# Graph network forward pass with convolution, attention and edge-feature layers

A Trainium2 kernel in raw Bass, and a series of changes to it. Each change is traced through the code, then its result is given.

The kernel runs stages one after another; `stage_edges` builds, for each of 25 blocks of 125 destination nodes, adjacency counts, masks and summed edge features. For each pair of 125-edge groups in a block's window, the sync engine loads `ea`, the scalar and vector engines split it into `f_hilo` and `f_low`, and the tensor engine computes `mlp` in PSUM bank 7. The vector engine makes the one-hot tables `dst_hot` and `src_hot`; 25 chunk matmuls for each half accumulate counts, and the `esum` matmuls accumulate `r_hi` and `r_lo`. After a window the scalar and vector engines copy PSUM into `a_out` and `e_out`, and gpsimd stores these and `m_out` to DRAM. Counting semaphores, some with starting increments given by the tensor engine, order the reuse of these buffers.

## The inputs

The reference program's inputs, by name, type and shape:

~~~text
x: float32 [3125, 256]
src: int32 [50000]
dst: int32 [50000]
edge_attr_64: float32 [50000, 64]
L0_gnn_W1: float32 [256, 256]
L0_gnn_b1: float32 [256]
L0_gnn_W2: float32 [256, 256]
L0_gnn_b2: float32 [256]
L0_gnn_W3: float32 [256, 256]
L0_gnn_b3: float32 [256]
L1_gnn_Wv: float32 [256, 256]
L1_gnn_bv: float32 [256]
L1_gnn_wq: float32 [256]
L1_gnn_bq: float32 []
L1_gnn_wk: float32 [256]
L1_gnn_bk: float32 []
L2_gnn_eps: float32 []
L2_gnn_ee_w1: float32 [64, 256]
L2_gnn_ee_b1: float32 [256]
L2_gnn_ee_w2: float32 [256, 256]
L2_gnn_ee_b2: float32 [256]
L2_gnn_w1: float32 [256, 1024]
L2_gnn_b1: float32 [1024]
L2_gnn_g1: float32 [1024]
L2_gnn_be1: float32 [1024]
L2_gnn_w2: float32 [1024, 1024]
L2_gnn_b2: float32 [1024]
L2_gnn_g2: float32 [1024]
L2_gnn_be2: float32 [1024]
L2_gnn_w3: float32 [1024, 256]
L2_gnn_b3: float32 [256]
L2_gnn_bn_g: float32 [256]
L2_gnn_bn_b: float32 [256]
L3_gnn_W1: float32 [256, 256]
L3_gnn_a1_src: float32 [256]
L3_gnn_a1_dst: float32 [256]
L3_gnn_b1: float32 [256]
L3_gnn_W2: float32 [256, 256]
L3_gnn_a2_src: float32 [256]
L3_gnn_a2_dst: float32 [256]
L3_gnn_b2: float32 [256]
~~~

## The kernel

This version passes the check below. Parts that the changes do not touch are left out, as marked.

~~~python
import numpy as np
from contextlib import ExitStack
import concourse.bass as bass
from concourse import mybir
F32 = mybir.dt.float32
F16 = mybir.dt.float16
BF16 = mybir.dt.bfloat16
I32 = mybir.dt.int32
ALU = mybir.AluOpType
ACT = mybir.ActivationFunctionType
AX = mybir.AxisListType
N, D, E, EDIM, HID = 3125, 256, 50000, 64, 1024
P = 125
NB = N // P
NPAIR = E // (2 * P)
PAD = 128
LO = 2048.0
BIG = 1e30
LN_EPS = 1e-5
SLOPE = 0.2
GB = 5
NG = NB // GB
CENTER = 1562
TAKEN = []
class Core:
    pass
def sb_of(nc, ctx):
    return lambda name, shape, dt: ctx.enter_context(nc.sbuf_tensor(name, shape, dt))
def sem_of(nc, ctx):
    def sem(name):
        TAKEN.append(nc.alloc_semaphore(name))
        return TAKEN[-1]
    return sem
def recycle(nc):
    nc.clear_and_free_semaphores(TAKEN)
    TAKEN.clear()
    nc.all_engine_barrier()
def row_bcast(vec, parts, n):
    return bass.AP(vec.tensor, vec.offset, [[0, parts], [1, n]])
def stage_windows(nc, k, dst):
    with ExitStack() as ctx:
        sb, sem = sb_of(nc, ctx), sem_of(nc, ctx)
        H = NPAIR // 2
# ... lines 44 to 58 left out
        with nc.Block() as block:
            @block.sync
            def _(sp):
                sp.dma_start(pairs_i[:], dst.rearrange("(p a e) -> p a e", a=2, e=2 * P)).then_inc(s_in, 16)
                sp.wait_ge(s_win, 1)
                sp.dma_start(k.windows_dram, lohi_i[:]).then_inc(s_out, 16)
                sp.wait_ge(s_out, 16)
                sp.dma_start(k.windows[:], k.windows_dram.rearrange("b s -> (b s)")[None, :]).then_inc(s_out, 16)
                sp.wait_ge(s_out, 32)
            @block.gpsimd
            def _(pool):
                pool.memset(k.src_iota[:], 9999.0)
                pool.drain()
                pool.iota(k.src_iota[:, :, 0:P], pattern=[[P, NB], [1, P]], base=-CENTER, channel_multiplier=0,
                          allow_small_or_imprecise_dtypes=True)
                pool.iota(k.dst_iota[:], pattern=[[1, P]], base=0, channel_multiplier=0,
                          allow_small_or_imprecise_dtypes=True)
                pool.iota(blk_lo[:], pattern=[[0, 1]], base=0, channel_multiplier=P,
                          allow_small_or_imprecise_dtypes=True)
                pool.iota(blk_hi[:], pattern=[[0, 1]], base=P, channel_multiplier=P,
                          allow_small_or_imprecise_dtypes=True)
                pool.iota(pair_id[:], pattern=[[1, 2], [2, H]], base=1, channel_multiplier=0,
                          allow_small_or_imprecise_dtypes=True)
                pool.memset(k.ident[:], 0.0)
                pool.drain()
                pool.affine_select(out=k.ident[:], in_=k.ident[:], compare_op=ALU.not_equal, fill=1.0, base=0,
                                   pattern=[[-1, 128]], channel_multiplier=1)
                pool.drain().then_inc(s_tab, 1)
            @block.vector
            def _(dve):
                dve.memset(ones[:], 1.0)
                dve.wait_ge(s_in, 16)
                dve.tensor_copy(pairs[:], pairs_i[:])
                dve.drain()
                dve.tensor_reduce(ext[:, 0:2], pairs[:], AX.X, ALU.min)
                dve.tensor_reduce(ext[:, 2:4], pairs[:], AX.X, ALU.max)
                dve.wait_ge(s_tab, 1)
                dve.tensor_copy(k.ident16[:], k.ident[0:P, 0:P])
                dve.drain()
                for s in range(4):
                    dve.tensor_scalar(diag[:, s, :], k.ident[0:H, 0:H], ext[:, s:s + 1], None, ALU.mult)
                dve.drain().then_inc(s_diag, 1)
                dve.wait_ge(s_row, 1)
                dve.tensor_scalar(meets[:], rows[:, 2:4, :], blk_lo[:, 0:1], None, ALU.is_ge)
                dve.drain()
                dve.scalar_tensor_tensor(meets[:], rows[:, 0:2, :], blk_hi[:, 0:1], meets[:], ALU.is_lt, ALU.mult)
                dve.drain()
                dve.scalar_tensor_tensor(cand[:, 0], pair_id[:], float(NPAIR + 1), meets[:], ALU.subtract, ALU.mult)
                dve.tensor_tensor(cand[:, 1], pair_id[:], meets[:], ALU.mult)
                dve.drain()
                dve.tensor_reduce(lohi[:, 0:1], cand[:, 0], AX.XY, ALU.min)
                dve.tensor_reduce(lohi[:, 1:2], cand[:, 1], AX.XY, ALU.max)
                dve.drain()
                dve.tensor_scalar(lohi[:, 0:1], lohi[:, 0:1], float(NPAIR), float(NPAIR - 1), ALU.add, ALU.min)
                dve.drain()
                dve.scalar_tensor_tensor(lohi[:, 1:2], lohi[:, 0:1], 1.0, lohi[:, 1:2], ALU.add, ALU.max)
                dve.drain()
                dve.tensor_copy(lohi_i[:], lohi[:])
                dve.drain().then_inc(s_win, 1)
            @block.tensor
            def _(pe):
                pe.wait_ge(s_diag, 1)
                for s in range(4):
                    mm = pe.matmul(rows[:, s, :], ones[:, :], diag[:, s, :], start=(s == 0), stop=True,
                                   skip_group_check=True)
                mm.then_inc(s_row, 1)
def stage_edges(nc, k, srcT, dstT, eaT, ee_w1, ee_b1):
    SCALE = 16.0
    B_HI, B_LO = EDIM, 96
    with ExitStack() as ctx:
        sb, sem = sb_of(nc, ctx), sem_of(nc, ctx)
        ids_i = sb("ids_i", [P, 2, 2 * NPAIR], I32)
        src_f = sb("src_f", [P, 2 * NPAIR], F32)
        dst_f = sb("dst_f", [P, 2 * NPAIR], F32)
        dst_blk = sb("dst_blk", [P, P], F16)
        src_hot = sb("src_hot", [P, 2, NB, PAD], F16)
        dst_hot = sb("dst_hot", [P, 2, P], F16)
        ea = sb("ea", [128, 2, P], F32)
        f_hilo = sb("f_hilo", [128, 2, P], F16)
        f_low = sb("f_low", [B_LO + 1, 2, P], F16)
        w_in = sb("w_in_e", [128, 2, D], F32)
        w_hi = sb("w_hi_e", [128, D], F16)
        w_low = sb("w_low_e", [128, D], F16)
        r_hi = sb("r_hi", [P, 2, D + 1], F16)
        r_lo = sb("r_lo", [P, 2, D], F16)
        zero = sb("zero_e", [P, 512], F16)
        a_out = sb("a_out", [128, N], F16)
        m_out = sb("m_out", [128, N], BF16)
        e_out = sb("e_out", [P, D], F32)
        s_ids, s_w, s_set, s_store, s_mstore = (sem(x) for x in ("e_ids", "e_w", "e_set", "e_store", "e_mstore"))
        s_ea, s_fhi, s_flo, s_mlp, s_rhi, s_rlo, s_hot, s_acc, s_evac, s_free, s_masks, s_mfree = (sem(x) for x in (
            "e_ea", "e_fhi", "e_flo", "e_mlp", "e_rhi", "e_rlo", "e_hot", "e_acc", "e_evac", "e_free", "e_masks",
            "e_mfree"))
        s_used = [sem("e_used0"), sem("e_used1")]
        mlp = k.ps[0:P, 7, :].rearrange("p (i f) -> p i f", i=2)
        esum = k.ps[0:P, 6, 128:128 + D + 1]
        def chunk(c):
            return k.ps[:, c // 4, (c % 4) * P:(c % 4 + 1) * P]
        def window(eng, b):
            at2 = b * 2
            lo_at = k.windows[0:1, at2:at2 + 1] if isinstance(b, int) else k.windows[0:1, bass.ds(at2, 1)]
            hi_at = k.windows[0:1, at2 + 1:at2 + 2] if isinstance(b, int) else k.windows[0:1, bass.ds(at2 + 1, 1)]
            lo = eng.value_load(lo_at, min_val=0, max_val=NPAIR - 1)
            hi = eng.value_load(hi_at, min_val=1, max_val=NPAIR)
            return lo, hi
        def dram(t, b):
            return t[b] if isinstance(b, int) else t[bass.ds(b, 1)].rearrange("a p n -> (a p) n")
        with nc.Block() as block:
            @block.sync
            def _(sp):
                sp.dma_start(ids_i[:, 0], srcT).then_inc(s_ids, 16)
                sp.dma_start(ids_i[:, 1], dstT).then_inc(s_ids, 16)
                for half in range(2):
                    sp.dma_start(w_in[half * EDIM:(half + 1) * EDIM, 0, :], ee_w1).then_inc(s_w, 16)
                sp.wait_ge(s_set, 1)
                for row in (B_HI, B_LO):
                    sp.dma_start(w_in[row:row + 1, 1, :], ee_b1[None, :]).then_inc(s_w, 16)
                done = sp.alloc_register("sp_pairs")
                sp.reg_mov(done, 0)
                with sp.Fori(0, NB) as b:
                    lo, hi = window(sp, b)
                    with sp.Fori(lo, hi) as j:
                        t = sp.snap(done)
                        sp.wait_ge(s_flo, t + 1)
                        sp.wait_ge(s_fhi, t * 2 + 2)
                        for half in range(2):
                            sp.dma_start(ea[half * EDIM:(half + 1) * EDIM].rearrange("p i e -> p (i e)"),
                                         eaT[:, bass.ds(j * (2 * P), 2 * P)]).then_inc(s_ea, 16)
                        sp.reg_add(done, done, 1)
            @block.gpsimd
            def _(pool):
                with pool.Fori(0, NB) as b:
                    pool.wait_ge(s_evac, b * 2 + 4)
                    pool.drain()
                    pool.dma_start(dram(k.a_dram, b), a_out[:]).then_inc(s_store, 16)
                    pool.dma_start(dram(k.e_dram, b), e_out[:]).then_inc(s_store, 16)
                    pool.wait_ge(s_store, b * 32 + 32)
                    pool.sem_inc(s_free, 1)
                    pool.wait_ge(s_masks, b + 1)
                    pool.drain()
                    pool.dma_start(dram(k.m_dram, b), m_out[:]).then_inc(s_mstore, 16)
                    pool.wait_ge(s_mstore, b * 16 + 16)
                    pool.sem_inc(s_mfree, 1)
            @block.vector
            def _(dve):
                dve.memset(w_in[EDIM:128, 1, :], 0.0)
                dve.drain().then_inc(s_set, 1)
                dve.memset(zero[:], 0.0)
                dve.memset(r_hi[:, :, D:D + 1], 1.0)
                dve.memset(f_low[B_HI:B_LO], 1.0)
                dve.memset(f_low[B_LO:B_LO + 1], 1.0 / LO)
                dve.tensor_scalar(dst_blk[:], k.dst_iota[0:P], float(-CENTER), None, ALU.add)
                dve.wait_ge(s_ids, 32)
                dve.tensor_scalar(src_f[:], ids_i[:, 0], float(-CENTER), None, ALU.add)
                dve.tensor_scalar(dst_f[:], ids_i[:, 1], float(-CENTER), None, ALU.add)
                dve.wait_ge(s_w, 64)
                dve.tensor_copy(w_hi[:], w_in[:, 0, :])
                dve.tensor_scalar(w_in[EDIM:128, 1, :], w_in[EDIM:128, 1, :], SCALE, None, ALU.mult)
                dve.drain()
                dve.tensor_tensor(w_in[0:EDIM, 0, :], w_in[0:EDIM, 0, :], w_hi[0:EDIM], ALU.subtract)
                dve.tensor_copy(w_low[EDIM:128], w_in[EDIM:128, 1, :])
                dve.drain()
                dve.tensor_scalar(w_low[0:EDIM], w_in[0:EDIM, 0, :], LO, None, ALU.mult)
                dve.tensor_tensor(w_in[B_LO:B_LO + 1, 1, :], w_in[B_LO:B_LO + 1, 1, :], w_low[B_LO:B_LO + 1], ALU.subtract)
                dve.drain()
                dve.tensor_scalar(w_low[B_LO:B_LO + 1], w_in[B_LO:B_LO + 1, 1, :], LO, None, ALU.mult)
                dve.drain().then_inc(s_set, 1)
                done = dve.alloc_register("dve_pairs")
                dve.reg_mov(done, 0)
                def masks(b):
                    dve.wait_ge(s_evac, b * 2 + 4)
                    dve.wait_ge(s_mfree, b + 1)
                    dve.tensor_scalar(m_out[:], a_out[:], 0.0, -BIG, ALU.is_equal, ALU.mult)
                    dve.drain().then_inc(s_masks, 1)
                def body(b, first=False):
                    lo, hi = window(dve, b)
                    with dve.Fori(lo, hi) as j:
                        t = dve.snap(done)
                        dve.wait_ge(s_fhi, t * 2 + 4)
                        dve.scalar_tensor_tensor(f_hilo[EDIM:128], ea[EDIM:128], SCALE, f_hilo[EDIM:128], ALU.mult,
                                                 ALU.subtract).then_inc(s_flo, 1)
                        for i in range(2):
                            dve.wait_ge(s_acc, t * 2 + (i + 1))
                            dve.tensor_scalar(dst_hot[:, i, :], dst_blk[:], dst_f[:, bass.ds(j * 2 + i, 1)], None, ALU.is_equal)
                            dve.wait_ge(s_used[i], t + 1)
                            dve.tensor_scalar(src_hot[:, i], k.src_iota[0:P], src_f[:, bass.ds(j * 2 + i, 1)], None,
                                              ALU.is_equal).then_inc(s_hot, 1)
                        dve.wait_ge(s_rhi, t + 1)
                        dve.scalar_tensor_tensor(r_lo[:], mlp[:], 0.0, r_hi[:, :, 0:D], ALU.max,
                                                 ALU.subtract).then_inc(s_rlo, 1)
                        dve.reg_add(done, done, 1)
                    dve.tensor_scalar(dst_blk[:], dst_blk[:], float(P), None, ALU.add)
                    if not first:
                        masks(b - 1)
                    dve.wait_ge(s_free, b + 1)
                    t = dve.snap(done)
                    dve.wait_ge(s_acc, t * 2 + 2)
                    dve.tensor_copy(a_out[:, 16 * P:24 * P].rearrange("p (k n) -> p k n", k=2), k.ps[:, 4:6, 0:4 * P])
                    dve.tensor_copy(a_out[:, 24 * P:], chunk(24))
                    dve.tensor_copy(col(k.deg, b), esum[:, D:D + 1])
                    dve.tensor_scalar(e_out[:], esum[:, 0:D], 1.0 / SCALE, None, ALU.mult)
                    dve.drain().then_inc(s_evac, 1)
                body(0, first=True)
                with dve.Fori(1, NB) as b:
                    body(b)
                masks(NB - 1)
            @block.scalar
            def _(act):
                act.preload_act_table(ACT.Relu)
                act.wait_ge(s_set, 2)
                done = act.alloc_register("act_pairs")
                act.reg_mov(done, 0)
                def body(b, first=False):
                    lo, hi = window(act, b)
                    with act.Fori(lo, hi) as j:
                        t = act.snap(done)
                        act.wait_ge(s_ea, t * 32 + 32)
                        act.wait_ge(s_mlp, t * 2 + 2)
                        act.activation(f_hilo[:], ea[:], ACT.Copy, scale=SCALE).then_inc(s_fhi, 1)
                        act.activation(f_low[0:EDIM], ea[0:EDIM], ACT.Copy, scale=SCALE / LO).then_inc(s_fhi, 1)
                        act.wait_ge(s_acc, t * 2 + 2)
                        act.wait_ge(s_mlp, t * 2 + 4)
                        act.activation(r_hi[:, :, 0:D], mlp[:], ACT.Relu).then_inc(s_rhi, 1)
                        act.reg_add(done, done, 1)
                    if not first:
                        act.wait_ge(s_masks, b)
                    act.wait_ge(s_free, b + 1)
                    t = act.snap(done)
                    act.wait_ge(s_acc, t * 2 + 2)
                    act.copy(a_out[:, 0:16 * P].rearrange("p (k n) -> p k n", k=4), k.ps[:, 0:4, 0:4 * P])
                    act.drain().then_inc(s_evac, 1)
                body(0, first=True)
                with act.Fori(1, NB) as b:
                    body(b)
            @block.tensor
            def _(pe):
                pe.sem_inc(s_mlp, 2)
                pe.sem_inc(s_acc, 2)
                pe.sem_inc(s_evac, 2)
                pe.sem_inc(s_flo, 1)
                pe.sem_inc(s_fhi, 2)
                pe.sem_inc(s_free, 1)
                pe.sem_inc(s_mfree, 1)
                pe.sem_inc(s_used[0], 1)
                pe.sem_inc(s_used[1], 1)
                pe.wait_ge(s_set, 2)
                done = pe.alloc_register("pe_pairs")
                pe.reg_mov(done, 0)
                with pe.Fori(0, NB) as b:
                    lo, hi = window(pe, b)
                    pe.wait_ge(s_evac, b * 2 + 2)
                    for bank in range(7):
                        pe.matmul(k.ps[:, bank, :], zero[:, 0:128], zero[:], start=True, stop=True,
                                  skip_group_check=True)
                    with pe.Fori(lo, hi) as j:
                        t = pe.snap(done)
                        pe.wait_ge(s_flo, t + 2)
                        for i in range(2):
                            pe.matmul(mlp[:, i], f_hilo[:, i, :], w_hi[:], start=True, stop=False,
                                      skip_group_check=True)
                            pe.matmul(mlp[:, i], f_low[:, i, :], w_low[0:B_LO + 1], start=False, stop=True,
                                      skip_group_check=True).then_inc(s_mlp, 1)
                        for i in range(2):
                            pe.wait_ge(s_hot, t * 2 + (i + 1))
                            for c in range(NB):
                                mm = pe.matmul(chunk(c), src_hot[:, i, c, :], dst_hot[:, i, :], start=False, stop=False,
                                               skip_group_check=True)
                            mm.then_inc(s_used[i], 1)
                        pe.wait_ge(s_rlo, t + 1)
                        for i in range(2):
                            pe.matmul(esum, dst_hot[:, i, :], r_hi[:, i, :], start=False, stop=False,
                                      skip_group_check=True)
                            pe.matmul(esum[:, 0:D], dst_hot[:, i, :], r_lo[:, i, :], start=False, stop=False,
                                      skip_group_check=True).then_inc(s_acc, 1)
                        pe.reg_add(done, done, 1)
def in_steps(eng, step, tail):
    for i in range(GB):
        step(i, i)
    with eng.Fori(1, NG) as it:
        for i in range(GB):
            step(it * GB + i, i)
    for i in range(tail):
        step(NB + i, i)
def at(s, lag, first=0):
    return not isinstance(s, int) or first <= s - lag < NB
def slot(s, lag, i):
    return (i - lag) % GB
BANK3 = (0, 1, 0, 1, 2)
def split(dve, hi, lo, x2048):
    dve.tensor_scalar(hi, x2048, 1.0 / LO, None, ALU.mult)
    dve.drain()
    return dve.scalar_tensor_tensor(lo, hi, -LO, x2048, ALU.mult, ALU.add)
def stage_first_split(nc, k, x, parts):
    with ExitStack() as ctx:
# ... lines 353 to 355 left out
        with nc.Block() as block:
            @block.sync
            def _(sp):
                sp.dma_start(k.xs[:], x.rearrange("(b p) d -> p b d", p=P)).then_inc(s_x, 16)
            @block.scalar
            def _(act):
                act.wait_ge(s_deg, 1)
                act.activation(k.dinv[:], k.deg1[:], ACT.Sqrt).then_inc(s_root, 1)
            @block.vector
            def _(dve):
                dve.tensor_scalar(k.deg1[:], k.deg[:], 1.0, None, ALU.add).then_inc(s_deg, 1)
                dve.wait_ge(s_root, 1)
                dve.reciprocal(k.dinv[:], k.dinv[:])
                dve.drain()
                dve.tensor_scalar(k.dinv_lo[:], k.dinv[:], LO, None, ALU.mult)
                dve.wait_ge(s_x, 16)
                dve.drain()
                with dve.Fori(0, NB) as b:
                    dve.tensor_scalar(g[:, 0, :], k.xs[:, bass.ds(b, 1), :].rearrange("p a d -> p (a d)"),
                                      k.dinv_lo[:, bass.ds(b, 1)], None, ALU.mult)
                    dve.drain()
                    out = parts[:, bass.ds(b, 1), :].rearrange("p a d -> p (a d)")
                    split(dve, out[:, 0:D], out[:, D:2 * D], g[:, 0, :])
                    dve.drain()
def blk(t, b):
    if isinstance(b, int):
        return t[:, b, :]
    return t[:, bass.ds(b, 1), :].rearrange("p a n -> p (a n)")
def col(t, b):
    return t[:, b:b + 1] if isinstance(b, int) else t[:, bass.ds(b, 1)]
def stage_aggregate(nc, k, name, parts, finish, w, bias, out_parts=None, rb1=None, eps=None):
    gin = finish == "gin"
    with ExitStack() as ctx:
        sb0, sem0 = sb_of(nc, ctx), sem_of(nc, ctx)
        sb = lambda n, s, d: sb0(f"{name}_{n}", s, d)
        sem = lambda n: sem0(f"{name}_{n}")
        a_ring = sb("a_ring", [128, GB, N], F16)
        wt = sb("w", [128, 2, D], F32)
        brow = sb("bias", [P, D], F32)
# ... lines 395 to 413 left out
        with nc.Block() as block:
            @block.sync
            def _(sp):
                sp.dma_start(wt[:], w.rearrange("(h p) n -> p h n", h=2)).then_inc(s_w, 16)
                sp.dma_start(brow[:], row_bcast(bias, P, D)).then_inc(s_w, 16)
                if gin:
                    sp.dma_start(rb1row[:], row_bcast(rb1, P, D)).then_inc(s_w, 16)
                    sp.dma_start(eps1[:], row_bcast(eps, P, 1)).then_inc(s_w, 16)
                for i in range(GB):
                    sp.dma_start(a_ring[:, i, :], k.a_dram[i]).then_inc(s_a[i], 16)
                    if gin:
                        sp.dma_start(e_in[:, i, :], k.e_dram[i]).then_inc(s_e[i], 16)
                with sp.Fori(1, NG) as it:
                    for i in range(GB):
                        b = it * GB + i
                        sp.wait_ge(s_agg, it * GB + (i - GB + 1))
                        sp.dma_start(a_ring[:, i, :], k.a_dram[bass.ds(b, 1)].rearrange("a p n -> (a p) n")).then_inc(s_a[i], 16)
                        if gin:
                            sp.wait_ge(s_er, it * GB + (i - GB + 1))
                            sp.dma_start(e_in[:, i, :], k.e_dram[bass.ds(b, 1)].rearrange("a p n -> (a p) n")).then_inc(s_e[i], 16)
            @block.tensor
            def _(pe):
                pe.wait_ge(s_w, 16 * nw)
                def step(s, i, it=None):
                    if at(s, 0):
                        pe.wait_ge(s_a[i], 16 if it is None else it * 16 + 16)
                        bank = BANK3[i]
                        for c in range(NB):
                            pe.matmul(k.ps[0:P, bank, :], a_ring[0:P, i, c * P:(c + 1) * P], parts[:, c, :],
                                      start=(c == 0), stop=False)
                        pe.matmul(k.ps[0:P, bank, :], k.ident16[:], blk(parts, s), start=False,
                                  stop=True).then_inc(s_agg, 1)
                    if at(s, 1):
# ... lines 447 to 470 left out
            def _(act):
                def step(s, i):
                    if at(s, 0):
                        act.wait_ge(s_agg, s + 1)
                        act.mul(z_lo[:, i, :], k.ps[0:P, BANK3[i], D:2 * D], 1.0 / LO).then_inc(s_zlo, 1)
                    if at(s, 1):
                        act.wait_ge(s_tr, s)
                        if not isinstance(s, int) or s >= GB + 1:
                            act.wait_ge(s_y, s - GB)
                        act.copy(zt[:, slot(s, 1, i)], ps_t).then_inc(s_zt, 1)
                in_steps(act, step, 1)
            @block.vector
# ... lines 483 to 528 left out
def stage_project(nc, k, name, source, norm, w=None, bias=None, wq=None, wk=None, bq=None, bk=None, parts=None):
    project = w is not None
    with ExitStack() as ctx:
# ... lines 532 to 549 left out
        with nc.Block() as block:
            @block.sync
            def _(sp):
                if project:
                    sp.dma_start(wt[:], w.rearrange("(h p) n -> p h n", h=2)).then_inc(s_w, 16)
                    sp.dma_start(wqk[:, 0, :], row_bcast(wq, P, D)).then_inc(s_w, 16)
                    sp.dma_start(wqk[:, 1, :], row_bcast(wk, P, D)).then_inc(s_w, 16)
                    if bias is not None:
                        sp.dma_start(brow[:], row_bcast(bias, P, D)).then_inc(s_w, 16)
                    if bq is not None:
                        sp.dma_start(bqk[:, 0:1], row_bcast(bq, P, 1)).then_inc(s_w, 16)
                        sp.dma_start(bqk[:, 1:2], row_bcast(bk, P, 1)).then_inc(s_w, 16)
            @block.scalar
            def _(act):
                if norm:
                    act.wait_ge(s_var, 1)
                    act.activation(k.rstd[:], k.rstd[:], ACT.Sqrt).then_inc(s_root, 1)
                if not project:
                    return
                def step(s, i):
                    act.wait_ge(s_tr, s + 1)
                    act.copy(xt[:, i], ps_t[BANK3[i]]).then_inc(s_xt, 1)
                in_steps(act, step, 0)
            @block.tensor
            def _(pe):
                if not project:
                    return
                pe.wait_ge(s_w, 16 * loads)
                def step(s, i):
                    if at(s, 0):
                        pe.wait_ge(s_x, s + 1)
                        for h in range(2):
                            tr = pe.transpose(ps_t[BANK3[i]][:, h, :], xin[:, i, h * 128:(h + 1) * 128],
                                              k.ident[0:P, 0:P])
                        tr.then_inc(s_tr, 1)
                    if at(s, 1):
                        j = slot(s, 1, i)
                        pe.wait_ge(s_xt, s)
                        if not isinstance(s, int) or s >= 3:
                            pe.wait_ge(s_h, s - 2)
                        for h in range(2):
                            mm = pe.matmul(ps_y[BANK3[j]], xt[:, j, h, :], wt[:, h, :], start=(h == 0), stop=(h == 1))
                        mm.then_inc(s_y, 1)
                in_steps(pe, step, 1)
# ... lines 594 to 646 left out
def stage_attention(nc, k, name, finish, bias=None):
    GW = GB * P
    AHEAD = 20
    E_SLOTS, P_SLOTS = 2, 3
    with ExitStack() as ctx:
# ... lines 652 to 674 left out
        def spread(r):
            return (k.ps[0:P, 5 + 2 * r, 0:4 * P].rearrange("p (j n) -> p j n", j=4),
                    k.ps[0:P, 6, r * P:(r + 1) * P])
        def piece(dram, g, n):
            src = dram[g * GB:(g + 1) * GB] if isinstance(g, int) else dram[bass.ds(g * GB, GB)]
            return src.rearrange("b p n -> p b n")[:, :, n * GB * P:(n + 1) * GB * P]
        def chunk(tile, c):
            return tile[0:P, c // GB, :, (c % GB) * P:(c % GB + 1) * P]
        def e_slot(c):
            return c % E_SLOTS if c < NB - 1 else E_SLOTS
        def p_slot(c):
            return c % P_SLOTS if c < NB - 1 else P_SLOTS
        def maxima(c):
            return range(NB * c // AHEAD, NB * (c + 1) // AHEAD) if c < AHEAD else ()
# ... lines 689 to 693 left out
        with nc.Block() as block:
            @block.sync
            def _(sp):
                if bias is not None:
                    sp.dma_start(brow[:], row_bcast(bias, P, D)).then_inc(s_w, 16)
                for n in range(NG):
                    sp.dma_start(masks[:, n], piece(k.m_dram, 0, n)).then_inc(s_mask[n], 16)
                for n in range(NG):
                    sp.dma_start(counts[:, n], piece(k.a_dram, 0, n)).then_inc(s_cnt[n], 16)
                for n in range(NG):
                    sp.wait_ge(s_max, GB * (n + 1))
                    sp.dma_start(masks[:, n], piece(k.m_dram, 1, n)).then_inc(s_mask[n], 16)
                def body(g, last_mask):
                    for n in range(NG):
                        if not last_mask:
                            sp.wait_ge(s_max, g * NB + (NB + GB * (n + 1)))
                            sp.dma_start(masks[:, n], piece(k.m_dram, g + 2, n)).then_inc(s_mask[n], 16)
                        sp.wait_ge(s_p, g * NB + GB * (n + 1))
                        sp.dma_start(counts[:, n], piece(k.a_dram, g + 1, n)).then_inc(s_cnt[n], 16)
                with sp.Fori(0, NG - 2) as g:
                    body(g, False)
                body(NG - 2, True)
            @block.scalar
            def _(act):
                act.preload_act_table(ACT.Exp)
                def body(g, first, last):
                    act.wait_ge(s_bc, g + 1)
                    if not first:
                        act.wait_ge(s_e, g * NB)
                    for r in range(2):
                        many, one = spread(r)
                        act.copy(rrow[:, r, 0:4, :], many)
                        act.copy(rrow[:, r, 4, :], one)
                    act.drain().then_inc(s_r, 1)
                    for c in range(NB):
                        if not (first and c < E_SLOTS):
                            act.wait_ge(s_x, g * NB + (c - E_SLOTS + 1))
                        m = e_slot(c)
                        act.activation(e[:, m, 0, :], rrow[:, 0].rearrange("p j n -> p (j n)"), ACT.Exp,
                                       bias=k.q[:, c:c + 1])
                        act.activation(e[:, m, 1, :], rrow[:, 1].rearrange("p j n -> p (j n)"), ACT.Exp,
                                       bias=k.q_slope[:, c:c + 1]).then_inc(s_e, 1)
                groups(act, body)
            @block.vector
            def _(dve):
# ... lines 739 to 743 left out
                def greatest(g, c):
# ... lines 745 to 748 left out
                    else:
                        dve.wait_ge(s_max, g * NB + c)
                        dve.scalar_tensor_tensor(qmax[:], chunk(masks, c), k.q[:, c:c + 1], qmax[:], ALU.add,
                                                 ALU.max).then_inc(s_max, 1)
                def of_group(tile, g):
                    return tile[:, g * GB:(g + 1) * GB] if isinstance(g, int) else tile[:, bass.ds(g * GB, GB)]
                def limits(g):
# ... lines 756 to 797 left out
                def body(g, first, last):
                    for c in range(NB):
# ... lines 800 to 803 left out
                        dve.tensor_tensor(x[:].rearrange("p j n -> p (j n)"), e[:, m, 0, :], e[:, m, 1, :],
                                          ALU.max).then_inc(s_x, 1)
                        if not last:
                            for n in maxima(c):
# ... lines 808 to 865 left out
def stage_mlp(nc, k, w):
    KH = HID // 128
    with ExitStack() as ctx:
# ... lines 869 to 898 left out
        with nc.Block() as block:
            @block.sync
            def _(sp):
                sp.dma_start(w1[:], w["w1"].rearrange("(c p) n -> p c n", p=128)).then_inc(s_w, 16)
                sp.dma_start(w2[:], w["w2"].rearrange("(c p) n -> p c n", p=128)).then_inc(s_w, 16)
                sp.dma_start(w3[:], w["w3"].rearrange("(c p) n -> p c n", p=128)).then_inc(s_w, 16)
                for n, v in enumerate(("b1", "b2")):
                    sp.dma_start(rows[:, n, :], row_bcast(w[v], P, HID)).then_inc(s_w, 16)
                for n, v in enumerate(("b3", "bn_g", "bn_b")):
                    sp.dma_start(rows3[:, n, :], row_bcast(w[v], P, D)).then_inc(s_w, 16)
                for n, v in enumerate(("g1", "be1", "g2", "be2")):
                    with nc.allow_non_contiguous_dma(reason="4 vectors of 1024"):
                        sp.dma_start(cols[:, n, :], w[v].rearrange("(c p) -> p c", p=128)).then_inc(s_w, 16)
# ... lines 912 to 918 left out
            def _(pe):
                pe.wait_ge(s_w, 16 * 12)
                def turn_input(b):
# ... lines 922 to 924 left out
                    tr.then_inc(s_tr0, 1)
                def first(b, begin=False):
                    pe.wait_ge(s_ht, b + 1)
                    if not begin:
# ... lines 929 to 934 left out
                def turn(l, b):
                    pe.wait_ge(s_un[l], b + 1)
                    for c in range(KH):
                        tr = pe.transpose(ps_u[:, c // 4, c % 4, :], un[:, l, c * 128:(c + 1) * 128], k.ident[0:P, 0:P])
                        if c % 4 == 3:
                            tr.then_inc(s_tr[l], 1)
                def second(b, n, bring_in=False):
                    for c in range(KH):
                        if n == 0:
# ... lines 944 to 978 left out
            def _(act):
                act.preload_act_table(ACT.Sqrt)
                act.wait_ge(s_w, 16 * 12)
                def head(b):
                    act.wait_ge(s_tr0, b + 1)
                    act.copy(ht[:], ps_h).then_inc(s_ht, 1)
                def root(l, b):
                    act.wait_ge(s_var[l], b + 1)
                    act.activation(rs[:, l, 0:1], rs[:, l, 0:1], ACT.Sqrt).then_inc(s_root[l], 1)
                def hidden(l, b):
                    root(l, b)
                    act.wait_ge(s_scale[l], b + 1)
                    act.activation(un[:, l, :], u[:, l, :], ACT.Identity, bias=rs[:, l, 1:2],
                                   scale=rs[:, l, 0:1]).then_inc(s_un[l], 1)
                def turned(l, b):
                    for c in range(KH):
                        if c % 4 == 0:
                            act.wait_ge(s_tr[l], b * 2 + (c // 4 + 1))
                        act.activation(ut[:, l, c, :], ps_u[:, c // 4, c % 4, :], ACT.Relu,
                                       bias=cols[:, 2 * l + 1, c:c + 1],
                                       scale=cols[:, 2 * l, c:c + 1]).then_inc(s_ut[l], 1)
                def before():
                    head(0)
# ... lines 1002 to 1022 left out
            def _(dve):
                dve.wait_ge(s_w, 16 * 12)
                def scales(l, b):
# ... lines 1026 to 1030 left out
                    dve.drain()
                def hidden(l, b, begin=False):
                    dve.wait_ge(s_mm[l], b * (l + 1) + (l + 1))
                    if not begin:
# ... lines 1035 to 1042 left out
                    dve.scalar_tensor_tensor(rs[:, l, 1:2], mv[:, l, 0:1], -1.0, rs[:, l, 0:1], ALU.mult,
                                             ALU.mult).then_inc(s_scale[l], 1)
                def bring(b, begin=False):
                    if not begin:
                        dve.wait_ge(s_tr0, b)
                    dve.tensor_scalar(hin[:], blk(k.y, b), 1.0, None, ALU.mult).then_inc(s_in, 1)
                def out(b):
# ... lines 1050 to 1062 left out
                    dve.drain()
                    dve.scalar_tensor_tensor(blk(k.xs, b), r3[:], 0.0, blk(k.xs, b), ALU.max, ALU.add)
                    dve.drain()
                    dve.bn_stats(blk(k.stats, b), blk(k.xs, b))
# ... lines 1067 to 1079 left out
def stage_add_loops(nc, k):
    with ExitStack() as ctx:
        sb, sem = sb_of(nc, ctx), sem_of(nc, ctx)
        diag = sb("loops", [P, NB, P], F16)
        open_ = sb("loops_open", [P, NB, P], BF16)
        s_in, s_add, s_out = sem("l_in"), sem("l_add"), sem("l_out")
        with nc.Block() as block:
            @block.sync
            def _(sp):
                for b in range(NB):
                    sp.dma_start(diag[:, b, :], k.a_dram[b, 0:P, b * P:(b + 1) * P]).then_inc(s_in, 16)
                    sp.dma_start(open_[:, b, :], k.m_dram[b, 0:P, b * P:(b + 1) * P]).then_inc(s_in, 16)
                sp.wait_ge(s_add, 1)
                for b in range(NB):
                    sp.dma_start(k.a_dram[b, 0:P, b * P:(b + 1) * P], diag[:, b, :]).then_inc(s_out, 16)
                    sp.dma_start(k.m_dram[b, 0:P, b * P:(b + 1) * P], open_[:, b, :]).then_inc(s_out, 16)
                sp.wait_ge(s_out, 32 * NB)
            @block.vector
            def _(dve):
                dve.wait_ge(s_in, 32 * NB)
                each = k.ident16[:].unsqueeze(1).to_broadcast([P, NB, P])
                dve.tensor_tensor(diag[:], diag[:], each, ALU.add)
                dve.scalar_tensor_tensor(open_[:], each, 0.0, open_[:], ALU.is_equal, ALU.mult)
                dve.drain().then_inc(s_add, 1)
# ... lines 1104 to 1109 left out
            def _(sp):
                sp.dma_start(out.rearrange("(b p) d -> p b d", p=P), k.xs[:]).then_inc(s_store, 16)
                sp.wait_ge(s_store, 16)
def program(nc, ins, outs, upto=99):
    TAKEN.clear()
    with ExitStack() as ctx:
        sb = sb_of(nc, ctx)
        k = Core()
        k.ps = ctx.enter_context(nc.psum_tensor("ps", [128, 8, 512], F32))
        k.ident = sb("ident", [128, 128], F32)
        k.ident16 = sb("ident16", [P, P], F16)
        k.windows = sb("windows", [1, 2 * NB], I32)
        k.deg, k.deg1, k.dinv, k.dinv_lo, k.rstd, k.mean, k.q, k.kk, k.q_slope = (sb(v, [P, NB], F32) for v in (
# ... lines 1123 to 1125 left out
        k.windows_dram = nc.dram_tensor("windows_dram", (NB, 2), I32).ap()
        k.a_dram = nc.dram_tensor("a_dram", (NB, 128, N), F16).ap()
        k.m_dram = nc.dram_tensor("m_dram", (NB, 128, N), BF16).ap()
        k.e_dram = nc.dram_tensor("e_dram", (NB, P, D), F32).ap()
        with ExitStack() as early:
            sbe = sb_of(nc, early)
            k.src_iota = sbe("src_iota", [128, NB, PAD], F16)
            k.dst_iota = sbe("dst_iota", [128, P], F32)
            stage_windows(nc, k, ins["dst"])
            stage_edges(nc, k, ins["srcT"], ins["dstT"], ins["eaT"], ins["L2_gnn_ee_w1"], ins["L2_gnn_ee_b1"])
        k.xs = sb("xs", [P, NB, D], F32)
        def finish():
            stage_last(nc, k, outs["out"])
        with ExitStack() as gcn:
            sbg = sb_of(nc, gcn)
            pa, pb = sbg("parts_a", [P, NB, 2 * D], F16), sbg("parts_b", [P, NB, 2 * D], F16)
            stage_first_split(nc, k, ins["x"], pa)
            stage_aggregate(nc, k, "g1", pa, "gcn", ins["W1T"], ins["L0_gnn_b1"], out_parts=pb)
            stage_aggregate(nc, k, "g2", pb, "gcn", ins["W2T"], ins["L0_gnn_b2"], out_parts=pa)
            stage_aggregate(nc, k, "g3", pa, "last", ins["W3T"], ins["L0_gnn_b3"])
        if upto == 1:
            return finish()
        with ExitStack() as att:
            k.h = sb_of(nc, att)("h_att", [P, NB, D + 1], F32)
# ... lines 1150 to 1152 left out
        if upto == 2:
            return finish()
        k.y = sb("y", [P, NB, D], F32)
        with ExitStack() as gin:
            pa = sb_of(nc, gin)("parts_c", [P, NB, 2 * D], F16)
            stage_project(nc, k, "p2", k.xs, True, parts=pa)
            stage_aggregate(nc, k, "gi", pa, "gin", ins["L2_gnn_ee_w2"], ins["L2_gnn_ee_b2"],
                            rb1=ins["L2_gnn_ee_b1"], eps=ins["L2_gnn_eps"])
        stage_mlp(nc, k, {v: ins["L2_gnn_" + v] for v in ("w1", "w2", "w3", "b1", "b2", "b3", "g1", "be1", "g2", "be2", "bn_g", "bn_b")})
        if upto == 3:
            return finish()
        recycle(nc)
        stage_add_loops(nc, k)
        k.h = sb("h_att2", [P, NB, D + 1], F32)
        stage_project(nc, k, "p3", k.xs, True, ins["L3_gnn_W1"], None, ins["L3_gnn_a1_src"], ins["L3_gnn_a1_dst"])
        stage_attention(nc, k, "t3", "relu", ins["L3_gnn_b1"])
        stage_project(nc, k, "p4", k.y, False, ins["L3_gnn_W2"], None, ins["L3_gnn_a2_src"], ins["L3_gnn_a2_dst"])
        stage_attention(nc, k, "t4", "both", ins["L3_gnn_b2"])
        stage_project(nc, k, "p5", k.xs, True)
        finish()
_AS_THEY_ARE = ("x", "dst", "L0_gnn_b1", "L0_gnn_b2", "L0_gnn_b3", "L1_gnn_Wv", "L1_gnn_bv", "L1_gnn_wq", "L1_gnn_bq",
                "L1_gnn_wk", "L1_gnn_bk", "L2_gnn_eps", "L2_gnn_ee_w1", "L2_gnn_ee_b1", "L2_gnn_ee_w2", "L2_gnn_ee_b2",
                "L2_gnn_w1", "L2_gnn_b1", "L2_gnn_g1", "L2_gnn_be1", "L2_gnn_w2", "L2_gnn_b2", "L2_gnn_g2",
                "L2_gnn_be2", "L2_gnn_w3", "L2_gnn_b3", "L2_gnn_bn_g", "L2_gnn_bn_b", "L3_gnn_W1", "L3_gnn_a1_src",
                "L3_gnn_a1_dst", "L3_gnn_b1", "L3_gnn_W2", "L3_gnn_a2_src", "L3_gnn_a2_dst", "L3_gnn_b2")
def kernel(**inputs):
    import concourse.bacc as bacc
    from concourse.bass_utils import run_bass_kernel_spmd
    a = {n: np.ascontiguousarray(inputs[n]).reshape(inputs[n].shape or (1,)) for n in _AS_THEY_ARE}
    a["srcT"] = np.ascontiguousarray(inputs["src"].reshape(E // P, P).T)
    a["dstT"] = np.ascontiguousarray(inputs["dst"].reshape(E // P, P).T)
    a["eaT"] = np.ascontiguousarray(inputs["edge_attr_64"].T)
    for n in ("W1", "W2", "W3"):
        a[n + "T"] = np.ascontiguousarray(inputs["L0_gnn_" + n].T)
    nc = bacc.Bacc("TRN2", target_bir_lowering=False, num_devices=1)
    ins = {n: nc.dram_tensor("in_" + n, v.shape, mybir.dt.from_np(v.dtype), kind="ExternalInput").ap()
           for n, v in a.items()}
    out = nc.dram_tensor("out_x", (N, D), F32, kind="ExternalOutput").ap()
    program(nc, ins, {"out": out})
    r = run_bass_kernel_spmd(nc, [{"in_" + n: v for n, v in a.items()}], core_ids=[0])
    return r.results[0]["out_x"]
~~~

## The check

Each version is built for the chip and then run in the instruction-level simulator with its race detector on. The run must end, and the outputs must be finite and agree with the reference within bounds. A version can fail by a data race (a PSUM bank conflict among them), a semaphore race, a deadlock, NaN or inf, wrong values, a read of memory that it has not written, or a refusal by the build. The simulator fills memory that was never written with NaN and refuses most reads of bytes that still belong to an earlier tile.

## Change 1, to the kernel above

~~~diff
--- before.py
+++ after.py
@@ -133,7 +133,8 @@
         dst_blk = sb("dst_blk", [P, P], F16)
         src_hot = sb("src_hot", [P, 2, NB, PAD], F16)
         dst_hot = sb("dst_hot", [P, 2, P], F16)
-        ea = sb("ea", [128, 2, P], F32)
+        sum_hot = sb("sum_hot", [P, 2, P], F16)
+        ea = sb("ea", [128, 2, 2 * P], F32)
         f_hilo = sb("f_hilo", [128, 2, P], F16)
         f_low = sb("f_low", [B_LO + 1, 2, P], F16)
         w_in = sb("w_in_e", [128, 2, D], F32)
@@ -150,6 +151,8 @@
             "e_ea", "e_fhi", "e_flo", "e_mlp", "e_rhi", "e_rlo", "e_hot", "e_acc", "e_evac", "e_free", "e_masks",
             "e_mfree"))
         s_used = [sem("e_used0"), sem("e_used1")]
+        s_sumhot = sem("e_sumhot")
+        s_seen, s_ready = sem("e_seen"), sem("e_ready")
         mlp = k.ps[0:P, 7, :].rearrange("p (i f) -> p i f", i=2)
         esum = k.ps[0:P, 6, 128:128 + D + 1]
         def chunk(c):
@@ -161,6 +164,8 @@
             lo = eng.value_load(lo_at, min_val=0, max_val=NPAIR - 1)
             hi = eng.value_load(hi_at, min_val=1, max_val=NPAIR)
             return lo, hi
+        def slot_of(tile, t):
+            return tile[:, bass.ds(t % 2, 1)].rearrange("p a (i e) -> p (a i) e", i=2)
         def dram(t, b):
             return t[b] if isinstance(b, int) else t[bass.ds(b, 1)].rearrange("a p n -> (a p) n")
         with nc.Block() as block:
@@ -181,8 +186,9 @@
                         t = sp.snap(done)
                         sp.wait_ge(s_flo, t + 1)
                         sp.wait_ge(s_fhi, t * 2 + 2)
+                        sp.wait_ge(s_ea, t * 32 + 32)
                         for half in range(2):
-                            sp.dma_start(ea[half * EDIM:(half + 1) * EDIM].rearrange("p i e -> p (i e)"),
+                            sp.dma_start(ea[half * EDIM:(half + 1) * EDIM, bass.ds(t % 2, 1)].rearrange("p a e -> p (a e)"),
                                          eaT[:, bass.ds(j * (2 * P), 2 * P)]).then_inc(s_ea, 16)
                         sp.reg_add(done, done, 1)
             @block.gpsimd
@@ -195,7 +201,7 @@
                     pool.wait_ge(s_store, b * 32 + 32)
                     pool.sem_inc(s_free, 1)
                     pool.wait_ge(s_masks, b + 1)
-                    pool.drain()
+                    pool.sem_inc(s_seen, 1)
                     pool.dma_start(dram(k.m_dram, b), m_out[:]).then_inc(s_mstore, 16)
                     pool.wait_ge(s_mstore, b * 16 + 16)
                     pool.sem_inc(s_mfree, 1)
@@ -234,13 +240,13 @@
                     lo, hi = window(dve, b)
                     with dve.Fori(lo, hi) as j:
                         t = dve.snap(done)
-                        dve.wait_ge(s_fhi, t * 2 + 4)
-                        dve.scalar_tensor_tensor(f_hilo[EDIM:128], ea[EDIM:128], SCALE, f_hilo[EDIM:128], ALU.mult,
+                        dve.wait_ge(s_fhi, t * 2 + 6)
+                        dve.scalar_tensor_tensor(f_hilo[EDIM:128], slot_of(ea[EDIM:128], t), SCALE, f_hilo[EDIM:128], ALU.mult,
                                                  ALU.subtract).then_inc(s_flo, 1)
                         for i in range(2):
-                            dve.wait_ge(s_acc, t * 2 + (i + 1))
+                            dve.wait_ge(s_used[i], t + 1)
+                            dve.wait_ge(s_sumhot, t + 1)
                             dve.tensor_scalar(dst_hot[:, i, :], dst_blk[:], dst_f[:, bass.ds(j * 2 + i, 1)], None, ALU.is_equal)
-                            dve.wait_ge(s_used[i], t + 1)
                             dve.tensor_scalar(src_hot[:, i], k.src_iota[0:P], src_f[:, bass.ds(j * 2 + i, 1)], None,
                                               ALU.is_equal).then_inc(s_hot, 1)
                         dve.wait_ge(s_rhi, t + 1)
@@ -272,13 +278,16 @@
                     lo, hi = window(act, b)
                     with act.Fori(lo, hi) as j:
                         t = act.snap(done)
-                        act.wait_ge(s_ea, t * 32 + 32)
                         act.wait_ge(s_mlp, t * 2 + 2)
-                        act.activation(f_hilo[:], ea[:], ACT.Copy, scale=SCALE).then_inc(s_fhi, 1)
-                        act.activation(f_low[0:EDIM], ea[0:EDIM], ACT.Copy, scale=SCALE / LO).then_inc(s_fhi, 1)
+                        act.wait_ge(s_ea, t * 32 + 64)
+                        act.sem_inc(s_ready, 1)
+                        act.activation(f_hilo[:], slot_of(ea, t), ACT.Copy, scale=SCALE).then_inc(s_fhi, 1)
+                        act.activation(f_low[0:EDIM], slot_of(ea[0:EDIM], t), ACT.Copy, scale=SCALE / LO).then_inc(s_fhi, 1)
                         act.wait_ge(s_acc, t * 2 + 2)
                         act.wait_ge(s_mlp, t * 2 + 4)
                         act.activation(r_hi[:, :, 0:D], mlp[:], ACT.Relu).then_inc(s_rhi, 1)
+                        act.wait_ge(s_hot, t * 2 + 2)
+                        act.copy(sum_hot[:], dst_hot[:]).then_inc(s_sumhot, 1)
                         act.reg_add(done, done, 1)
                     if not first:
                         act.wait_ge(s_masks, b)
@@ -295,8 +304,10 @@
                 pe.sem_inc(s_mlp, 2)
                 pe.sem_inc(s_acc, 2)
                 pe.sem_inc(s_evac, 2)
-                pe.sem_inc(s_flo, 1)
-                pe.sem_inc(s_fhi, 2)
+                pe.sem_inc(s_flo, 2)
+                pe.sem_inc(s_ea, 32)
+                pe.sem_inc(s_sumhot, 1)
+                pe.sem_inc(s_fhi, 4)
                 pe.sem_inc(s_free, 1)
                 pe.sem_inc(s_mfree, 1)
                 pe.sem_inc(s_used[0], 1)
@@ -312,7 +323,7 @@
                                   skip_group_check=True)
                     with pe.Fori(lo, hi) as j:
                         t = pe.snap(done)
-                        pe.wait_ge(s_flo, t + 2)
+                        pe.wait_ge(s_flo, t + 3)
                         for i in range(2):
                             pe.matmul(mlp[:, i], f_hilo[:, i, :], w_hi[:], start=True, stop=False,
                                       skip_group_check=True)
@@ -325,10 +336,11 @@
                                                skip_group_check=True)
                             mm.then_inc(s_used[i], 1)
                         pe.wait_ge(s_rlo, t + 1)
+                        pe.wait_ge(s_sumhot, t + 2)
                         for i in range(2):
-                            pe.matmul(esum, dst_hot[:, i, :], r_hi[:, i, :], start=False, stop=False,
+                            pe.matmul(esum, sum_hot[:, i, :], r_hi[:, i, :], start=False, stop=False,
                                       skip_group_check=True)
-                            pe.matmul(esum[:, 0:D], dst_hot[:, i, :], r_lo[:, i, :], start=False, stop=False,
+                            pe.matmul(esum[:, 0:D], sum_hot[:, i, :], r_lo[:, i, :], start=False, stop=False,
                                       skip_group_check=True).then_inc(s_acc, 1)
                         pe.reg_add(done, done, 1)
 def in_steps(eng, step, tail):
~~~

The change gives `ea` two slots with larger starting counts, has the scalar engine copy `dst_hot` into `sum_hot` for the `esum` matmuls, and replaces one gpsimd drain with an increment of `s_seen`. Two things are to be checked: whether `s_ea`, `s_fhi` and `s_flo` protect each `ea` slot until its readers finish, and whether `sum_hot` and `dst_hot` are rewritten only after their last readers.

Slot `t % 2` of `ea` was last read for pair t - 2, by two activations and one vector split. `s_fhi` starts at 4 and `s_flo` at 2, so `sp.wait_ge(s_fhi, t * 2 + 2)` and `sp.wait_ge(s_flo, t + 1)` need 2(t - 1) and t - 1 further increments: pairs 0 to t - 2 are finished. `s_ea` starts at 32; the wait for 32t + 32 keeps one pair's load in flight, and the scalar engine's 32t + 64 means pair t has landed. The thresholds 2t + 6 and t + 3 each count t + 1 pairs above their starts.

The copy into `sum_hot` follows `act.wait_ge(s_acc, t * 2 + 2)`; from a start of 2, the `esum` matmuls of pairs 0 to t - 1 are complete. It also waits for `s_hot` at 2t + 2, both halves of pair t. `dst_hot` is read by the chunk matmuls and this copy; its rewrite waits for `s_used[i]` and `s_sumhot` at t + 1, each 1 plus t. Nothing waits on `s_seen`, and `s_masks` still orders the `m_out` store.

Verdict: it passes the check.

Result: the version passed the check.

## Change 2, on top of change 1

~~~diff
--- before.py
+++ after.py
@@ -186,16 +186,15 @@
                         t = sp.snap(done)
                         sp.wait_ge(s_flo, t + 1)
                         sp.wait_ge(s_fhi, t * 2 + 2)
-                        sp.wait_ge(s_ea, t * 32 + 32)
-                        for half in range(2):
-                            sp.dma_start(ea[half * EDIM:(half + 1) * EDIM, bass.ds(t % 2, 1)].rearrange("p a e -> p (a e)"),
-                                         eaT[:, bass.ds(j * (2 * P), 2 * P)]).then_inc(s_ea, 16)
+                        sp.wait_ge(s_ea, t * 16 + 16)
+                        sp.dma_start(ea[:, bass.ds(t % 2, 1)].rearrange("p a e -> p (a e)"),
+                                     eaT[:, bass.ds(j * (2 * P), 2 * P)]).then_inc(s_ea, 16)
                         sp.reg_add(done, done, 1)
             @block.gpsimd
             def _(pool):
                 with pool.Fori(0, NB) as b:
                     pool.wait_ge(s_evac, b * 2 + 4)
-                    pool.drain()
+                    pool.sem_inc(s_seen, 1)
                     pool.dma_start(dram(k.a_dram, b), a_out[:]).then_inc(s_store, 16)
                     pool.dma_start(dram(k.e_dram, b), e_out[:]).then_inc(s_store, 16)
                     pool.wait_ge(s_store, b * 32 + 32)
@@ -252,6 +251,8 @@
                         dve.wait_ge(s_rhi, t + 1)
                         dve.scalar_tensor_tensor(r_lo[:], mlp[:], 0.0, r_hi[:, :, 0:D], ALU.max,
                                                  ALU.subtract).then_inc(s_rlo, 1)
+                        dve.wait_ge(s_hot, t * 2 + 2)
+                        dve.tensor_scalar(sum_hot[:], dst_hot[:], 1.0, None, ALU.mult).then_inc(s_sumhot, 1)
                         dve.reg_add(done, done, 1)
                     dve.tensor_scalar(dst_blk[:], dst_blk[:], float(P), None, ALU.add)
                     if not first:
@@ -279,15 +280,13 @@
                     with act.Fori(lo, hi) as j:
                         t = act.snap(done)
                         act.wait_ge(s_mlp, t * 2 + 2)
-                        act.wait_ge(s_ea, t * 32 + 64)
+                        act.wait_ge(s_ea, t * 16 + 32)
                         act.sem_inc(s_ready, 1)
                         act.activation(f_hilo[:], slot_of(ea, t), ACT.Copy, scale=SCALE).then_inc(s_fhi, 1)
                         act.activation(f_low[0:EDIM], slot_of(ea[0:EDIM], t), ACT.Copy, scale=SCALE / LO).then_inc(s_fhi, 1)
                         act.wait_ge(s_acc, t * 2 + 2)
                         act.wait_ge(s_mlp, t * 2 + 4)
                         act.activation(r_hi[:, :, 0:D], mlp[:], ACT.Relu).then_inc(s_rhi, 1)
-                        act.wait_ge(s_hot, t * 2 + 2)
-                        act.copy(sum_hot[:], dst_hot[:]).then_inc(s_sumhot, 1)
                         act.reg_add(done, done, 1)
                     if not first:
                         act.wait_ge(s_masks, b)
@@ -305,7 +304,7 @@
                 pe.sem_inc(s_acc, 2)
                 pe.sem_inc(s_evac, 2)
                 pe.sem_inc(s_flo, 2)
-                pe.sem_inc(s_ea, 32)
+                pe.sem_inc(s_ea, 16)
                 pe.sem_inc(s_sumhot, 1)
                 pe.sem_inc(s_fhi, 4)
                 pe.sem_inc(s_free, 1)
@@ -1193,7 +1192,7 @@
     a = {n: np.ascontiguousarray(inputs[n]).reshape(inputs[n].shape or (1,)) for n in _AS_THEY_ARE}
     a["srcT"] = np.ascontiguousarray(inputs["src"].reshape(E // P, P).T)
     a["dstT"] = np.ascontiguousarray(inputs["dst"].reshape(E // P, P).T)
-    a["eaT"] = np.ascontiguousarray(inputs["edge_attr_64"].T)
+    a["eaT"] = np.concatenate([inputs["edge_attr_64"].T] * 2)
     for n in ("W1", "W2", "W3"):
         a[n + "T"] = np.ascontiguousarray(inputs["L0_gnn_" + n].T)
     nc = bacc.Bacc("TRN2", target_bir_lowering=False, num_devices=1)
~~~

The change loads `ea` with one DMA per pair from a doubled `eaT`, moves the `sum_hot` copy to the vector engine, and replaces the remaining gpsimd drain with an increment of `s_seen`. Two things are to be checked: whether the `s_ea` start count and thresholds match one DMA per pair, and whether the vector engine writes `sum_hot` after the previous pair's `esum` matmuls and the current `dst_hot` writes.

`eaT` now holds `edge_attr_64` transposed twice over, 128 rows, so one DMA fills all 128 partitions of slot `t % 2` and adds 16. `s_ea` starts at 16. The sync engine waits for 16t + 16, meaning pairs 0 to t - 1 have landed, so one load is in flight; the scalar engine's 16t + 32 is the start plus t + 1 full loads. Only the full 16 shows that the data has landed (the Trainium skill, "DMA: Bandwidth & Descriptors"), and no later load can fill the count.

The vector engine's write of `sum_hot` stands after `dve.wait_ge(s_rhi, t + 1)`. The Relu posting `s_rhi` follows `act.wait_ge(s_acc, t * 2 + 2)`, start 2, so the `esum` matmuls of pairs 0 to t - 1 are done. `dve.wait_ge(s_hot, t * 2 + 2)` waits for increments issued earlier in the same body, behind both `dst_hot` writes, so it is met and orders the read. The tensor engine's t + 2 is 1 plus t + 1 copies. Nothing waits on `s_seen`; `s_evac` still gates the stores.

Verdict: it passes the check.

Result: the version passed the check.

## Change 3, on top of change 2

~~~diff
--- before.py
+++ after.py
@@ -322,7 +322,7 @@
                                   skip_group_check=True)
                     with pe.Fori(lo, hi) as j:
                         t = pe.snap(done)
-                        pe.wait_ge(s_flo, t + 3)
+                        pe.wait_ge(s_flo, t + 2)
                         for i in range(2):
                             pe.matmul(mlp[:, i], f_hilo[:, i, :], w_hi[:], start=True, stop=False,
                                       skip_group_check=True)
~~~

The change lowers the tensor engine's wait on `s_flo` at the head of each pair from `t + 3` to `t + 2`. Two things are to be checked: whether `t + 2`, given the starting count of `s_flo`, implies that `f_hilo[EDIM:128]` of pair `t` is written, and whether `f_low[0:EDIM]` of that pair is also complete before the `mlp` matmuls read it.

`pe.sem_inc(s_flo, 2)` gives the starting count, and the vector engine adds one after each pair's split of `f_hilo[EDIM:128]`. Before pair t's split the count can be 2 + t. The new `pe.wait_ge(s_flo, t + 2)` is met by exactly that: for pair 0 it asks for 2, which the tensor engine itself has already added. It therefore shows nothing about `f_hilo` of pair t, neither the vector engine's split nor the scalar engine's activation before it.

`f_low[0:EDIM]` is written by the second activation. Its order ran through the same chain: the split waits for `s_fhi` at 2t + 6, and the tensor engine waited for the split. With the wait one short, `f_low` is unordered too. This second fault is met later, because the first `mlp` matmul reads `f_hilo` and the next one reads `f_low`.

Before the first `mlp` matmul of pair 0 the tensor engine's other waits in the stage are for `s_set` and for `s_evac` at 2, its own start. It clears seven banks and issues `pe.matmul(mlp[:, i], f_hilo[:, i, :], w_hi[:], start=True, stop=False,`. No wait connects that read to the scalar engine's write of `f_hilo`: a data race.

Verdict: it fails with a data race.

Result: the version failed with a data race.

~~~text
RaceCondition: Single-core race (core 0)
READ(f_hilo) without proper synchronization with prior op WRITE(f_hilo) which is Activation instruction #1, but this READ is only synchronized with Activation instructions through #0.
Prior Instruction I-547 : ACT Activation out=[dt.float16@f_hilo_set:[[250, 128], [1, 250]]] in=[dt.float32@ea_set:R[Activation_tmp_545][[500, 128], [1, 250]], 0, 16, 0] func=ActivationFunctionType.Copy  update:S[e_fhi]++1
Current Instruction I-723 :  PE Matmult wait:S[e_flo]>=R[PE_tmp_720] out=[dt.float32@ps_set+3584:[[4096, 125], [1, 256]]] in=[dt.float16@w_hi_e_set:[[256, 128], [1, 256]], dt.float16@f_hilo_set:[[250, 128], [1, 125]]] start_tensor_calc=True stop_tensor_calc=False tile_size=(128, 128) tile_position=(0, 0) 
~~~

## Change 4, to the kernel above

~~~diff
--- before.py
+++ after.py
@@ -195,7 +195,6 @@
                     pool.wait_ge(s_store, b * 32 + 32)
                     pool.sem_inc(s_free, 1)
                     pool.wait_ge(s_masks, b + 1)
-                    pool.drain()
                     pool.dma_start(dram(k.m_dram, b), m_out[:]).then_inc(s_mstore, 16)
                     pool.wait_ge(s_mstore, b * 16 + 16)
                     pool.sem_inc(s_mfree, 1)
~~~

The change removes the gpsimd drain between the wait on `s_masks` and the DMA that stores `m_out` to `m_dram`. Two things are to be checked: whether the wait on `s_masks` alone puts that DMA's read of `m_out` after the vector engine's write, and whether `s_mstore` and `s_mfree` hold the next write of `m_out` until the store has landed.

`m_out` is written in the stage by one instruction, the `tensor_scalar` in `masks`, and the next line is `dve.drain().then_inc(s_masks, 1)`. The increment sits on the vector engine's drain, so it fires once that write is finished. `masks` runs for blocks 0 to 24 in order, giving 25 increments from 0, and `pool.wait_ge(s_masks, b + 1)` needs the one for block b. The issuing sequencer takes a semaphore wait before it dispatches a DMA (the Trainium skill, "DMA: Bandwidth & Descriptors"), so the store reads a finished `m_out`. The removed drain waited for gpsimd's own work, and gpsimd never writes `m_out`.

The store adds 16 to `s_mstore`, and gpsimd waits for `b * 16 + 16`, the full count for blocks 0 to b, before `pool.sem_inc(s_mfree, 1)`. `s_mfree` starts at 1, so `dve.wait_ge(s_mfree, b + 1)` inside `masks` needs the stores of blocks 0 to b - 1. The next write of `m_out` follows the landing of the previous store. No semaphore count changes, so every wait is met as written.

Verdict: it passes the check.

Result: the version passed the check.
